# Spin matmuls in the PE stream: three fixed bursts around the layer norms and the expert loop replace the per-pair spin

A Trainium2 kernel in raw Bass, reviewed for correctness before it was run.

## The reference

~~~python
import numpy as np
import jax
import jax.numpy as jnp
def _softmax(x, axis=-1):
    return jax.nn.softmax(x, axis=axis)
def _gelu(x):
    return jax.nn.gelu(x, approximate=True)
def _silu(x):
    return jax.nn.silu(x)
def _sigmoid(x):
    return jax.nn.sigmoid(x)
def _layernorm(x, axis=-1, eps=1e-05):
    m = jnp.mean(x, axis=axis, keepdims=True)
    v = jnp.var(x, axis=axis, keepdims=True)
    return (x - m) / jnp.sqrt(v + eps)
def _scatter_add(tgt, idx, src, axis=0):
    return tgt.at[idx].add(src)
def _segment_sum(src, seg, n):
    return jax.ops.segment_sum(src, seg, n)
kernel_name = 'mk_audio_tower_d1_tok_audfeat256_r4_9af0e5'
def setup_inputs(seed: int=0):
    np.random.seed(seed)
    _w = jnp.asarray
    def _rec_inputs():
        import jax
        import jax.numpy as jnp
        _rk = jax.random.key(seed)
        x = -5.07413e-05 + 0.999912 * jax.random.normal(jax.random.fold_in(_rk, 1), (128, 125, 64), jnp.float32)
        return x
    x = _rec_inputs()
    def _L0_tok_setup():
        import jax, jax.numpy as jnp
        from jax import lax
        import numpy as np
        B, T, C, K, STRIDE = (16, 4000, 64, 5, 2)
        EPS = 0.001
        key = jax.random.key(seed)
        k0, k1, k2, k3 = jax.random.split(key, 4)
        x = jax.random.normal(k0, (B, T, C), dtype=jnp.float32)
        w = jax.random.normal(k1, (K, 1, C), dtype=jnp.float32) * 0.1
        b = jax.random.normal(k2, (C,), dtype=jnp.float32) * 0.01
        gamma = jnp.ones((C,), dtype=jnp.float32)
        beta = jnp.zeros((C,), dtype=jnp.float32)
        alpha = jnp.full((C,), 0.25, dtype=jnp.float32) + 0.01 * jax.random.normal(k3, (C,), dtype=jnp.float32)
        return {'x': x, 'w': w, 'b': b, 'gamma': gamma, 'beta': beta, 'alpha': alpha}
    _L0_tok_all = _L0_tok_setup()
    _L0_tok_in = {k: v for k, v in _L0_tok_all.items() if k in ('w', 'b', 'gamma', 'beta', 'alpha')}
    del _L0_tok_all
    def _L0_attn_setup():
        import jax, jax.numpy as jnp
        import numpy as np
        def phi_1(z):
            eps = 1e-12
            mask = jnp.abs(z) < eps
            z_safe = jnp.where(mask, eps, z)
            return jnp.where(mask, 1.0, jnp.expm1(z_safe) / z_safe)
        key = jax.random.key(seed)
        ks = jax.random.split(key, 4)
        B, L, Dm, N = (4, 512, 64, 16)
        u = jax.random.normal(ks[0], (B, L, Dm), dtype=jnp.float32)
        A_log = jnp.log(jnp.arange(1, N + 1, dtype=jnp.float32) * 0.1)
        D_param = jnp.ones((Dm,), jnp.float32)
        scale = jnp.ones((Dm,), jnp.float32)
        W_dt = jax.random.normal(ks[1], (Dm, Dm), dtype=jnp.float32) * 0.02
        b_dt = jnp.zeros((Dm,), jnp.float32)
        W_B = jax.random.normal(ks[2], (N, Dm), dtype=jnp.float32) * 0.02
        b_B = jnp.zeros((N,), jnp.float32)
        W_C = jax.random.normal(ks[3], (N, Dm), dtype=jnp.float32) * 0.02
        b_C = jnp.zeros((N,), jnp.float32)
        return dict(u=u, A_log=A_log, D_param=D_param, scale=scale, W_dt=W_dt, b_dt=b_dt, W_B=W_B, b_B=b_B, W_C=W_C, b_C=b_C)
    _L0_attn_all = _L0_attn_setup()
    _L0_attn_in = {k: v for k, v in _L0_attn_all.items() if k in ('A_log', 'D_param', 'scale', 'W_dt', 'b_dt', 'W_B', 'b_B', 'W_C', 'b_C')}
    del _L0_attn_all
    def _L0_ffn_setup():
        import jax, jax.numpy as jnp
        import numpy as np
        D_IN, D_HID, D_OUT = (64, 128, 64)
        N_EXPERTS, TOP_K = (64, 2)
        B, S = (8, 1024)
        key = jax.random.key(seed)
        ks = jax.random.split(key, 8)
        scale_in = 1.0 / np.sqrt(D_IN)
        scale_hid = 1.0 / np.sqrt(D_HID)
        return {'x': jax.random.normal(ks[0], (B, S, D_IN), dtype=jnp.float32), 'Wr': jax.random.uniform(ks[1], (D_IN, N_EXPERTS), jnp.float32, -scale_in, scale_in), 'br': jax.random.uniform(ks[2], (N_EXPERTS,), jnp.float32, -scale_in, scale_in), 'W1': jax.random.uniform(ks[3], (N_EXPERTS, D_IN, D_HID), jnp.float32, -scale_in, scale_in), 'b1': jax.random.uniform(ks[4], (N_EXPERTS, D_HID), jnp.float32, -scale_in, scale_in), 'W2': jax.random.uniform(ks[5], (N_EXPERTS, D_HID, D_OUT), jnp.float32, -scale_hid, scale_hid), 'b2': jax.random.uniform(ks[6], (N_EXPERTS, D_OUT), jnp.float32, -scale_hid, scale_hid)}
    _L0_ffn_all = _L0_ffn_setup()
    _L0_ffn_in = {k: v for k, v in _L0_ffn_all.items() if k in ('Wr', 'br', 'W1', 'b1', 'W2', 'b2')}
    del _L0_ffn_all
    return {'x': x, 'L0_tok_w': _L0_tok_in['w'], 'L0_tok_b': _L0_tok_in['b'], 'L0_tok_gamma': _L0_tok_in['gamma'], 'L0_tok_beta': _L0_tok_in['beta'], 'L0_tok_alpha': _L0_tok_in['alpha'], 'L0_attn_A_log': _L0_attn_in['A_log'], 'L0_attn_D_param': _L0_attn_in['D_param'], 'L0_attn_scale': _L0_attn_in['scale'], 'L0_attn_W_dt': _L0_attn_in['W_dt'], 'L0_attn_b_dt': _L0_attn_in['b_dt'], 'L0_attn_W_B': _L0_attn_in['W_B'], 'L0_attn_b_B': _L0_attn_in['b_B'], 'L0_attn_W_C': _L0_attn_in['W_C'], 'L0_attn_b_C': _L0_attn_in['b_C'], 'L0_ffn_Wr': _L0_ffn_in['Wr'], 'L0_ffn_br': _L0_ffn_in['br'], 'L0_ffn_W1': _L0_ffn_in['W1'], 'L0_ffn_b1': _L0_ffn_in['b1'], 'L0_ffn_W2': _L0_ffn_in['W2'], 'L0_ffn_b2': _L0_ffn_in['b2']}
def reference(x, L0_tok_w, L0_tok_b, L0_tok_gamma, L0_tok_beta, L0_tok_alpha, L0_attn_A_log, L0_attn_D_param, L0_attn_scale, L0_attn_W_dt, L0_attn_b_dt, L0_attn_W_B, L0_attn_b_B, L0_attn_W_C, L0_attn_b_C, L0_ffn_Wr, L0_ffn_br, L0_ffn_W1, L0_ffn_b1, L0_ffn_W2, L0_ffn_b2):
    import jax
    import jax.numpy as jnp
    def _L0_tok_ref(x, w, b, gamma, beta, alpha):
        import jax, jax.numpy as jnp
        from jax import lax
        import numpy as np
        B, T, C, K, STRIDE = (16, 4000, 64, 5, 2)
        EPS = 0.001
        y = lax.conv_general_dilated(x, w, window_strides=(STRIDE,), padding='SAME', dimension_numbers=('NWC', 'WIO', 'NWC'), feature_group_count=C) + b
        mean = jnp.mean(y, axis=(1, 2), keepdims=True)
        var = jnp.var(y, axis=(1, 2), keepdims=True)
        yn = (y - mean) * lax.rsqrt(var + EPS) * gamma + beta
        return jnp.where(yn > 0, yn, alpha * yn)
    def _L0_attn_ref(u, A_log, D_param, scale, W_dt, b_dt, W_B, b_B, W_C, b_C):
        import jax, jax.numpy as jnp
        import numpy as np
        def phi_1(z):
            eps = 1e-12
            mask = jnp.abs(z) < eps
            z_safe = jnp.where(mask, eps, z)
            return jnp.where(mask, 1.0, jnp.expm1(z_safe) / z_safe)
        B, L, Dm = u.shape
        N = A_log.shape[0]
        dt_input = u @ W_dt.T + b_dt
        B_vec = u @ W_B.T + b_B
        C_vec = u @ W_C.T + b_C
        dt = jax.nn.softplus(dt_input)
        A = -jnp.exp(A_log)
        dtA = dt[..., None] * A
        dA = jnp.exp(dtA)
        b = phi_1(dtA) * B_vec[:, :, None, :] * u[..., None]
        a_t = jnp.moveaxis(dA, 1, 0)
        b_t = jnp.moveaxis(b, 1, 0)
        h0 = jnp.zeros((B, Dm, N), u.dtype)
        def step(h, ab):
            a, bb = ab
            h = a * h + bb
            return (h, h)
        _, h_traj = jax.lax.scan(step, h0, (a_t, b_t))
        h_traj = jnp.moveaxis(h_traj, 0, 1)
        h_contrib = jnp.einsum('bln,bldn->bld', C_vec, h_traj)
        y_raw = h_contrib + D_param * u
        return y_raw * scale
    def _L0_ffn_ref(x, Wr, br, W1, b1, W2, b2):
        import jax, jax.numpy as jnp
        import numpy as np
        D_IN, D_HID, D_OUT = (64, 128, 64)
        N_EXPERTS, TOP_K = (64, 2)
        B, S = (8, 1024)
        Bx, Sx, D = x.shape
        xf = x.reshape(-1, D)
        T = xf.shape[0]
        E = Wr.shape[1]
        logits = xf @ Wr + br
        topk_logits, topk_idx = jax.lax.top_k(logits, TOP_K)
        gates = jax.nn.softmax(topk_logits, axis=1)
        combine = jnp.zeros((T, E), xf.dtype).at[jnp.arange(T)[:, None], topk_idx].add(gates)
        out = jnp.zeros((T, W2.shape[-1]), xf.dtype)
        for e in range(E):
            h = jax.nn.relu(xf @ W1[e] + b1[e])
            y = h @ W2[e] + b2[e]
            out = out + combine[:, e:e + 1] * y
        return out.reshape(Bx, Sx, -1)
    h = _L0_tok_ref(x, L0_tok_w, L0_tok_b, L0_tok_gamma, L0_tok_beta, L0_tok_alpha)
    h = h + _L0_attn_ref(_layernorm(h, axis=-1), L0_attn_A_log, L0_attn_D_param, L0_attn_scale, L0_attn_W_dt, L0_attn_b_dt, L0_attn_W_B, L0_attn_b_B, L0_attn_W_C, L0_attn_b_C)
    h = h + _L0_ffn_ref(_layernorm(h, axis=-1), L0_ffn_Wr, L0_ffn_br, L0_ffn_W1, L0_ffn_b1, L0_ffn_W2, L0_ffn_b2)
    return h
_drawn_inputs = setup_inputs
def setup_inputs(seed=0):
    import zlib
    import numpy as np
    out = dict(_drawn_inputs(seed))
    spreads = {'L0_tok_gamma': (1.0, 0.2),
     'L0_tok_beta': (0.0, 0.1),
     'L0_attn_D_param': (1.0, 0.2),
     'L0_attn_scale': (1.0, 0.2),
     'L0_attn_b_dt': (0.0, 0.8),
     'L0_attn_b_B': (0.0, 0.1),
     'L0_attn_b_C': (0.0, 0.1)}
    factors = {'L0_tok_alpha': 2.847, 'L0_attn_W_dt': 7.581, 'L0_ffn_b1': 5.021, 'L0_ffn_b2': 2.835}
    for name, (base, spread) in spreads.items():
        noise = np.random.default_rng([zlib.crc32(name.encode()), seed]).standard_normal(out[name].shape)
        drawn = base * np.exp(spread * noise) if base else spread * noise
        out[name] = jnp.asarray(drawn.astype(out[name].dtype))
    for name, factor in factors.items():
        out[name] = (out[name] * factor).astype(out[name].dtype)
    return out
~~~

## The kernel before

This version passed the check below.

Parts that the change does not touch are left out, as marked.

~~~python
from contextlib import ExitStack
import concourse.bass as bass
from concourse import mybir
F32 = mybir.dt.float32
BF16 = mybir.dt.bfloat16
I32 = mybir.dt.int32
U32 = mybir.dt.uint32
ALU = mybir.AluOpType
ACT = mybir.ActivationFunctionType
ET = mybir.EngineType
AX_X = mybir.AxisListType.X
P = 128
T_IN = 125
C = 64
TAPS = 5
L = 63
GL = 7
NG = L // GL
CHUNKS = 3
GPC = NG // CHUNKS
CL = GL * GPC
N = 16
S = L + 1
DC = 16
NDC = C // DC
U = DC * S
BANK = 512
E = 64
HID = 128
TOK = P * L
ROW = 68
TILES = L + E - 1
PAIRS = TILES // 2
UNIT = 3
EPS_GN = 0.001
EPS_LN = 1e-05
DT_MIN = 1e-19
DT_RESTART = 1e18
NPROJ = C + 2 * N
DVE_HC = (5, 13)
NV = len(DVE_HC)
NPL = N - NV
H_CR, HCV_CR, HCP_CR, ADD_CR, G_CR, H2_CR = 4, 1, 1, 2, 1, 1
RING = 4
WRING = 7
YRING = 4
WROW = HID + 2 * C + 1
def dve_upto(k):
    return sum(j in DVE_HC for j in range(k + 1)) - sum(j + N in DVE_HC for j in range(k + 1, 0))
def pool_upto(k):
    return k + 1 - dve_upto(k)
class Chain:
    def __init__(self, eng, sem, at=0):
        self.eng, self.sem, self.at = eng, sem, at
    def link(self, ins):
        ins.then_inc(self.sem, 1)
        self.at = self.at + 1
        self.eng.wait_ge(self.sem, self.at)
def build(nc, x, w, b, gamma, beta, alpha, A_log, D_param, scale, W_dt, b_dt, W_B, b_B, W_C, b_C,
          Wr, br, W1, b1, W2, b2, out):
    sorted_rows = [nc.dram_tensor(f"sorted_rows{k}", (TILES * P, C), F32, kind="Internal").ap() for k in range(2)]
    expert_out = [nc.dram_tensor(f"expert_out{k}", (TILES * P, C), F32, kind="Internal").ap() for k in range(2)]
    packed = nc.dram_tensor("packed", (E, P, WROW), F32, kind="Internal").ap()
    with ExitStack() as ctx:
        def sb(name, shape, dt=F32):
            return ctx.enter_context(nc.sbuf_tensor(name, shape, dt))
        def sem(name):
            return ctx.enter_context(nc.semaphore(name))
        XPAIRS = L + 2
        x_w1 = sb("x_w1", [P, XPAIRS * P])
        hg = sb("hg", [P, L, C])
        xp1 = sb("xp1", [P, L, ROW])
        dt_t = sb("dt_t", [P, C * S])
        xt = sb("xt", [P, XPAIRS * P])
        us_lg = sb("us_lg", [P, C * S])
        bc = sb("bc", [P, 2 * N, S])
        w_ring = sb("w_ring", [P, 4, U])
        hh_ring = sb("hh_ring", [P, 5, U])
        ident = sb("ident", [P, P])
        ident2 = sb("ident2", [P, C])
        ones = sb("ones", [P, P])
        tri = sb("tri", [P, P])
        spin = sb("spin", [P, BANK], BF16)
        wconv = sb("wconv", [P, 3, C])
        wcol = sb("wcol", [P, 3])
        wst = sb("wst", [NPROJ, C + 1])
        wcat = sb("wcat", [C + 1, NPROJ])
        wr = sb("wr", [C + 1, E])
        vecs = sb("vecs", [P, 6, C])
        a_log = sb("a_log", [P, N])
        a_exp = sb("a_exp", [P, 4, N])
        eps = sb("eps", [P, 3])
        stats = sb("stats", [P, NG, 6])
        gn = sb("gn", [P, 4])
        ln_s = sb("ln_s", [P, 4, CL])
        pad_rows = sb("pad_rows", [P, 2 * UNIT * C])
        mx = sb("mx", [P, L, 8])
        mi = sb("mi", [P, L, 8], U32)
        top = sb("top", [P, 7, L])
        iota_e = sb("iota_e", [P, E])
        iota_e_i = sb("iota_e_i", [P, E], I32)
        seg = sb("seg", [P, 3, CHUNKS, E])
        small = sb("small", [P, 7, E])
        small_i = sb("small_i", [P, E], I32)
        lstat = sb("lstat", [P, L, 6])
        lsm = sb("lsm", [P, 7, L])
        gate2 = sb("gate2", [P, L])
        slot_i = sb("slot_i", [P, 2, L], I32)
        tile_no_i = sb("tile_no_i", [P, 1], I32)
        tile_no = sb("tile_no", [P, 1])
        tile_e = sb("tile_e", [P, 2])
        te = sb("te", [1, 2 * P], I32)
        uT = xt[0:C + 1, 0:3 * GL * P].rearrange("p (k n) -> p k n", k=3)
        dt = dt_t[:, :]
        tmp = xt[:, 0:C * S]
        up = xt[:, C * S:2 * C * S]
        us3 = us_lg[:, :].rearrange("p (d s) -> p d s", s=S)
        logits = us_lg[:, 0:L * E].rearrange("p (l e) -> p l e", e=E)
        hh_flat = hh_ring[:, :, :].rearrange("p k n -> p (k n)")
        gtmp = hh_flat[:, 0:CL * C].rearrange("p (l d) -> p l d", d=C)
        mask = [v.rearrange("p (c e l) -> p c e l", c=CHUNKS, l=CL)
                for v in (hh_flat[:, 0:E * L], xt[:, C * S:C * S + E * L])]
        w_flat = w_ring[:, :, :].rearrange("p k n -> p (k n)")
        cen = w_flat[:, 0:2 * CL * C].rearrange("p (k l d) -> p k l d", k=2, d=C)
        sq = w_flat[:, 2 * CL * C:3 * CL * C].rearrange("p (l d) -> p l d", d=C)
        rank = [v.rearrange("p (c e l) -> p c e l", c=CHUNKS, l=CL) for v in (w_flat[:, 0:E * L], xt[:, 0:E * L])]
        o = WRING * 2 * WROW
        w_in = x_w1[:, 0:o].rearrange("p (k t n) -> p k t n", k=WRING, n=WROW)
        rows_in = x_w1[:, o:o + RING * UNIT * P].rearrange("p (k q n) -> p k q n", k=RING, n=P)
        o += RING * UNIT * P
        xT_e = x_w1[:, o:o + 2 * P].rearrange("p (k n) -> p k n", k=2)
        o += 2 * P
        hT_e = x_w1[:, o:o + 4 * P].rearrange("p (k t n) -> p k t n", k=2, n=P)
        o += 4 * P
        y_e = x_w1[:, o:o + YRING * 2 * C].rearrange("p (k t d) -> p k t d", k=YRING, d=C)
        y1 = xt[:, 0:L * C].rearrange("p (l d) -> p l d", d=C)
        y2 = xt[:, L * C:2 * L * C].rearrange("p (l d) -> p l d", d=C)
        ps = ctx.enter_context(nc.psum_tensor("ps", [P, 8, BANK], F32))
        def banks(a, n):
            return ps[:, a:a + n, :].rearrange("p k n -> p (k n)")
        s_x = [sem(f"s_x{g}") for g in range(NG)]
        s_settled = sem("s_settled")
        s_xready = sem("s_xready")
        s_vecs = sem("s_vecs")
        s_wcol = sem("s_wcol")
        s_wproj = sem("s_wproj")
        s_moew = sem("s_moew")
        s_pack = sem("s_pack")
        s_padw = sem("s_padw")
        s_zero = sem("s_zero")
        s_pool = sem("s_pool")
        s_ident = sem("s_ident")
        s_consts = sem("s_consts")
        s_spin = sem("s_spin")
        s_wconv = sem("s_wconv")
        s_xT = sem("s_xT")
        s_xTc = sem("s_xTc")
        s_conv = sem("s_conv")
        s_y = sem("s_y")
        s_wT = sem("s_wT")
        s_wcat = sem("s_wcat")
        s_dve = sem("s_dve")
        s_act = sem("s_act")
        s_gnvar = sem("s_gnvar")
        s_gnsd = sem("s_gnsd")
        s_cen = sem("s_cen")
        s_sq = sem("s_sq")
        s_var = sem("s_var")
        s_sd = sem("s_sd")
        s_ln = sem("s_ln")
        s_uT = sem("s_uT")
        s_uTc = sem("s_uTc")
        s_proj = sem("s_proj")
# ... lines 174 to 208 left out
        s_slot = sem("s_slot")
        s_disp = [sem(f"s_disp{k}") for k in range(2)]
        s_rows = [sem(f"s_rows{k}") for k in range(RING)]
        s_win = [sem(f"s_win{k}") for k in range(WRING)]
# ... lines 213 to 235 left out
        def _(sp):
# ... lines 237 to 261 left out
            sp.dma_start(packed[:, :, HID + C:HID + 2 * C], b2.unsqueeze(1).broadcast_to([E, P, C])).then_inc(s_pack, 16)
            sp.dma_start(packed[:, :, HID + 2 * C:WROW], b1.unsqueeze(2), allow_slow_non_contiguous=True).then_inc(s_pack, 16)
            def load_weights(h, q, es):
                n = h * PAIRS + q
# ... lines 266 to 269 left out
                    sp.dma_start(w_in[:, n % WRING, t, :], packed[bass.ds(es[t], 1), :, :].rearrange("a p n -> (a p) n")
                                 ).then_inc(s_win[n % WRING], 16)
            def load_rows(h, u):
                n = h * (PAIRS // UNIT) + u
                if n >= RING:
                    sp.wait_ge(s_rT, UNIT * (n - RING + 1))
                sp.dma_start(rows_in[:, n % RING], sorted_rows[h][u * (2 * UNIT * P):(u + 1) * (2 * UNIT * P), :].rearrange(
                    "(t p) r -> p t r", t=2 * UNIT)).then_inc(s_rows[n % RING], 16)
            sp.wait_ge(s_pack, 16 * 5)
            sp.wait_ge(s_xT, NG)
            units = PAIRS // UNIT
            u = 0
            for n in range(2 * PAIRS):
                h, q = n // PAIRS, n % PAIRS
                while n >= WRING and u <= (n - WRING + 2) // UNIT + 1 and u < 2 * units:
                    if u % units == 0:
                        sp.wait_ge(s_disp[u // units], 16 * L)
                    load_rows(u // units, u % units)
                    u = u + 1
                if q == 0:
                    sp.wait_ge(s_tei, h + 1)
                if q % 2 == 0:
                    es = experts(ET.SP, h * P + 2 * q)
                load_weights(h, q, es[2 * (q % 2):2 * (q % 2) + 2])
            for g in range(NG):
                sp.wait_ge(s_fin, g + 1)
                sp.dma_start(out[:, g * GL:(g + 1) * GL, :], hg[:, g * GL:(g + 1) * GL, :]
                             ).then_inc(s_out, 16)
            sp.wait_ge(s_out, 16 * NG)
        @block.gpsimd
        def _(pool):
            ch = Chain(pool, s_pool)
            ch.link(pool.memset(ident[:, :], 0.0))
            ch.link(pool.memset(ident2[:, :], 0.0))
            pool.affine_select(out=ident[:, :], in_=ident[:, :], compare_op=ALU.not_equal, fill=1.0, base=0,
                               pattern=[[-1, P]], channel_multiplier=1).then_inc(s_ident, 1)
            for s in range(2):
                ch.link(pool.affine_select(out=ident2[:, :], in_=ident2[:, :], compare_op=ALU.not_equal,
                                           fill=1.0, base=-C * s, pattern=[[-1, C]], channel_multiplier=1))
            ch.link(pool.memset(pad_rows[:, :], 0.0))
            ch.link(pool.memset(ones[:, :], 1.0))
            ch.link(pool.memset(tri[:, :], 1.0))
            ch.link(pool.affine_select(out=tri[:, :], in_=tri[:, :], compare_op=ALU.is_gt, fill=0.0, base=0,
                                       pattern=[[1, P]], channel_multiplier=-1))
            pool.iota(iota_e_i[:, :], [[1, E]], base=0, channel_multiplier=0).then_inc(s_consts, 1)
            pool.iota(tile_no_i[:, :], [[P, 1]], base=0, channel_multiplier=1).then_inc(s_consts, 1)
            pool.memset(us3[:, :, 0:1], 0.0).then_inc(s_consts, 1)
            pool.memset(spin[:, :], 1.0).then_inc(s_spin, 1)
            scale_b = vecs[:, 5, :].unsqueeze(2).broadcast_to([P, C, CL])
            pool.wait_ge(s_vecs, 16 * 6)
            for c in range(CHUNKS):
                pool.wait_ge(s_ln, c + 1)
                pool.tensor_tensor(us3[:, :, 1 + c * CL:1 + (c + 1) * CL],
                                   xp1[:, c * CL:(c + 1) * CL, 0:C].rearrange("p l d -> p d l"),
                                   scale_b, ALU.mult).then_inc(s_us, 1)
            up3 = up.rearrange("p (d s) -> p d s", s=S)
            def make_w(c, k):
                if k == 0:
                    pool.wait_ge(s_up, c + 1)
                pool.wait_ge(s_h, c * N + k + 1)
                settle(pool)
                pool.tensor_tensor(w_ring[:, k % 4, :].rearrange("p (d s) -> p d s", s=S),
                                   up3[:, bass.ds(c * DC, DC), :],
                                   bc[:, k:k + 1, :].broadcast_to([P, DC, S]), ALU.mult).then_inc(s_w, 1)
            def chunk(c, last):
                pool.wait_ge(s_add, c * (N + 1) + ADD_CR)
                settle(pool)
                pool.tensor_tensor(hh_ring[:, 4, :].rearrange("p (d s) -> p d s", s=S),
                                   us3[:, bass.ds(c * DC, DC), :],
                                   vecs[:, 4, bass.ds(c * DC, DC)].unsqueeze(2).broadcast_to([P, DC, S]),
                                   ALU.mult).then_inc(s_skip, 1)
                for k in range(N):
                    if k + 2 < N:
                        make_w(c, k + 2)
                    elif not last:
                        make_w(c + 1, k + 2 - N)
                    if k not in DVE_HC:
                        pool.wait_ge(s_h, c * N + k + 1 + H_CR)
                        pool.wait_ge(s_add, c * (N + 1) + k + ADD_CR)
                        pool.tensor_tensor(hc_buf(k), h_buf(k),
                                           bc[:, N + k:N + k + 1, :].broadcast_to([P, DC, S]),
                                           ALU.mult).then_inc(s_hcp, 1)
            pool.wait_ge(s_bdiv, 1)
            pool.wait_ge(s_us, CHUNKS)
            make_w(0, 0)
            make_w(0, 1)
            with pool.Fori(0, NDC - 1) as c:
                chunk(c, False)
            chunk(NDC - 1, True)
            pool.wait_ge(s_padw, 32)
            for k in range(2):
                for l in range(L):
                    if l % GL == 0:
                        if k == 0:
                            pool.wait_ge(s_ln2, l // GL + 1)
                        pool.wait_ge(s_slot, NG * k + l // GL + 1)
                    pool.indirect_dma_start(
                        out=sorted_rows[k], out_offset=bass.IndirectOffsetOnAxis(ap=slot_i[:, k, l:l + 1], axis=0),
                        in_=xp1[:, l, 0:C], in_offset=None).then_inc(s_disp[k], 16)
            for k, y in enumerate((y1, y2)):
                for j in range(YRING):
                    pool.wait_ge(s_st[j], 16 * (((k + 1) * PAIRS + YRING - 1 - j) // YRING))
                for l in range(L):
                    pool.indirect_dma_start(
                        out=y[:, l, :], out_offset=None, in_=expert_out[k],
                        in_offset=bass.IndirectOffsetOnAxis(ap=slot_i[:, k, l:l + 1], axis=0)
                    ).then_inc(s_yl[k][l // GL], 16)
        @block.tensor
        def _(pe):
            def x_transposes(g, k):
                pe.wait_ge(s_xready, g + 1)
                t = banks(2 * k, 2)
                for j in range(GL):
                    last = pe.transpose(t[:, j * P:(j + 1) * P],
                                        x_w1[:, (GL * g + 1 + j) * P:(GL * g + 2 + j) * P], ident[:, :])
                last.then_inc(s_xT, 1)
            def conv(g, k):
                o = ps[:, 6 + [0, 1, 0][k], :]
                for j in range(GL + 2):
                    lo, hi = max(j - 2, 0), min(j, GL - 1)
                    m = lo - (j - 2)
                    last = pe.matmul(o[:, lo * C:(hi + 1) * C], xt[:, (GL * g + j) * P:(GL * g + j + 1) * P],
                                     wconv[:, m:m + hi - lo + 1, :],
                                     start=(j == 0), stop=(j == GL + 1), skip_group_check=True)
                last.then_inc(s_conv, 1)
            pe.wait_ge(s_ident, 1)
            pe.wait_ge(s_zero, 4)
            x_transposes(0, 0)
            x_transposes(1, 1)
            pe.wait_ge(s_wconv, 3)
            for g in range(NG):
                k = g % GPC
                if g < NG - 2:
                    if g > 0:
                        pe.wait_ge(s_xTc, g)
                    x_transposes(g + 2, (k + 2) % 3)
                pe.wait_ge(s_xTc, min(g + 2, NG))
                if g > 0:
                    pe.wait_ge(s_y, g)
                conv(g, k)
            pe.wait_ge(s_wproj, 16 * 6)
            pe.transpose(ps[0:C + 1, 0, 0:NPROJ], wst[:, :], ident[0:NPROJ, 0:NPROJ]).then_inc(s_wT, 1)
            pe.wait_ge(s_wcat, 1)
            pe.wait_ge(s_y, NG)
            for c in range(CHUNKS):
                pe.wait_ge(s_ln, c + 1)
                if c > 0:
                    pe.wait_ge(s_uTc, GPC * c)
                for k in range(GPC):
                    if c > 0 and k + 1 < GPC:
                        pe.wait_ge(s_projc, GPC * (c - 1) + k + 2)
                    t = banks(2 * k, 2)
                    for j in range(GL):
                        last = pe.transpose(t[0:C + 1, j * P:(j + 1) * P],
                                            xp1[:, (GPC * c + k) * GL + j, 0:C + 1], ident[:, :])
                    last.then_inc(s_uT, 1)
                for k in range(GPC):
                    pe.wait_ge(s_uTc, GPC * c + k + 1)
                    g = GPC * c + k
                    if c > 0:
                        pe.wait_ge(s_projc, g - GPC + 1)
                    t = banks((2 * k + 6) % 8, 2)
                    for j in range(GL):
                        last = pe.matmul(t[:, j * P:j * P + NPROJ], uT[:, k, j * P:(j + 1) * P], wcat[:, :],
                                         start=True, stop=True)
                    last.then_inc(s_proj, 1)
            pe.wait_ge(s_projc, NG)
            with pe.Fori(0, NDC) as c:
                pe.wait_ge(s_h2, c + H2_CR)
                half = DC // 2
                for k in range(-1, N):
                    if k < 0:
                        pe.wait_ge(s_skip, c + 1)
                    elif k in DVE_HC:
                        pe.wait_ge(s_hcv, c * NV + dve_upto(k) + HCV_CR)
                    else:
                        pe.wait_ge(s_hcp, c * NPL + pool_upto(k) + HCP_CR)
                    buf = 4 if k < 0 else 2 + k % 2
                    for i in range(2):
                        last = pe.matmul(ps[:, i, :], ident[:, :], hh_ring[:, buf, i * BANK:(i + 1) * BANK],
                                         start=(k < 0), stop=(k == N - 1), skip_group_check=True)
                    last.then_inc(s_add, 1)
                    if k < 0:
                        for i in range(2):
                            pe.matmul(ps[:, i, :].rearrange("p (d s) -> p d s", s=S)[:, :, 1:S], ident[:, :],
                                      hg[:, :, bass.ds(c * DC + i * half, half)].rearrange("p l d -> p d l"),
                                      start=False, stop=False, skip_group_check=True)
            pe.wait_ge(s_moew, 16 * 2)
            pe.wait_ge(s_h2, NDC + H2_CR)
            def logits_of(g):
                pe.wait_ge(s_uTc, NG + g + 1)
                if g >= 2:
                    pe.wait_ge(s_lgc, g - 1)
                for j in range(GL):
                    last = pe.matmul(ps[:, 6 + g % 2, j * E:(j + 1) * E], uT[:, g % GPC, j * P:(j + 1) * P], wr[:, :],
                                     start=True, stop=True)
                last.then_inc(s_lg, 1)
            for g in range(NG):
                pe.wait_ge(s_ln2, g + 1)
                if g >= GPC:
                    pe.wait_ge(s_uTc, NG + g - GPC + 1)
                t = banks(2 * (g % GPC), 2)
                for j in range(GL):
                    last = pe.transpose(t[0:C + 1, j * P:(j + 1) * P], xp1[:, g * GL + j, 0:C + 1], ident[:, :])
                last.then_inc(s_uT, 1)
                if g > 0:
                    logits_of(g - 1)
            logits_of(NG - 1)
            for k in range(2):
                pe.wait_ge(s_cnt, k + 1)
                pe.wait_ge(s_uTc, 2 * NG)
                pe.matmul(ps[:, 0, 0:E], ones[:, :], small[:, 0, :], start=True, stop=True).then_inc(s_tot, 1)
                pe.matmul(ps[:, 1, 0:E], tri[:, :], small[:, 0, :], start=True, stop=True).then_inc(s_tot, 1)
                pe.wait_ge(s_te, k + 1)
                pe.transpose(ps[0:1, 2, 0:P], tile_e[:, k:k + 1], ident[:, :]).then_inc(s_teT, 1)
            pe.wait_ge(s_tei, 2)
            def rows_T(n):
                u = n // UNIT
                pe.wait_ge(s_rows[u % RING], 16 * (u // RING + 1))
                if n >= 2:
                    pe.wait_ge(s_rTc, n - 1)
                pe.transpose(ps[:, n % 2, 0:P], rows_in[:, u % RING, n % UNIT, :], ident[:, :]).then_inc(s_rT, 1)
            def hidden(n):
                pe.wait_ge(s_win[n % WRING], 32 * (n // WRING + 1))
                pe.wait_ge(s_rTc, n + 1)
                if n >= 2:
                    pe.wait_ge(s_reluA, n - 1)
                    pe.wait_ge(s_reluB, n - 1)
                for t in range(2):
                    last = pe.matmul(ps[:, 2 + 2 * (n % 2) + t, 0:P], w_in[t * C:(t + 1) * C, n % WRING, t, 0:HID],
                                     xT_e[t * C:(t + 1) * C, n % 2, :], start=True, stop=True)
                last.then_inc(s_hid, 1)
            def outputs(n):
                pe.wait_ge(s_reluA, n + 1)
                pe.wait_ge(s_reluB, n + 1)
                if n >= 2:
                    pe.wait_ge(s_yb, n - 1)
                pe.matmul(ps[:, 6 + n % 2, P:BANK], spin[:, 0:P], spin[:, P:BANK], start=True, stop=True)
                for t in range(2):
                    last = pe.matmul(ps[:, 6 + n % 2, t * C:(t + 1) * C], hT_e[:, n % 2, t, :],
                                     w_in[:, n % WRING, t, HID:HID + C], start=True, stop=True)
                last.then_inc(s_yps, 1)
            pe.wait_ge(s_spin, 1)
            rows_T(0)
            rows_T(1)
            hidden(0)
            for n in range(2 * PAIRS):
                if n + 2 < 2 * PAIRS:
                    rows_T(n + 2)
                if n + 1 < 2 * PAIRS:
                    hidden(n + 1)
                outputs(n)
        @block.scalar
        def _(act):
            act.dma_start(wcol[C:P, 1:2], w[3, 0, :].rearrange("(c a) -> c a", a=1)).then_inc(s_wcol, 16)
            act.dma_start(wcol[0:C, 1:2], w[2, 0, :].rearrange("(c a) -> c a", a=1)).then_inc(s_wcol, 16)
            act.dma_start(wcol[C:P, 2:3], w[1, 0, :].rearrange("(c a) -> c a", a=1)).then_inc(s_wcol, 16)
            act.dma_start(wcol[0:C, 2:3], w[0, 0, :].rearrange("(c a) -> c a", a=1)).then_inc(s_wcol, 16)
            for i, v in enumerate((b, gamma, beta, alpha, D_param, scale)):
                act.dma_start(vecs[:, i, :], v.rearrange("(a c) -> a c", a=1).broadcast_to([P, C])
                              ).then_inc(s_vecs, 16)
            act.dma_start(a_log[:, :], A_log.rearrange("(a c) -> a c", a=1).broadcast_to([P, N])
                          ).then_inc(s_aexp, 16)
            with act.Fori(0, CHUNKS) as c:
                for k in range(GPC):
                    g = GPC * c + k
                    act.wait_ge(s_xT, g + 1)
                    settle(act)
                    act.activation(xt[:, bass.ds((GL * g + 1) * P, GL * P)], banks(2 * k, 2)[:, 0:GL * P],
                                   ACT.Copy).then_inc(s_xTc, 1)
            act.wait_ge(s_wT, 1)
            act.activation(wcat[:, :], ps[0:C + 1, 0, 0:NPROJ], ACT.Copy).then_inc(s_wcat, 1)
            act.wait_ge(s_gnvar, 1)
            act.activation(gn[:, 2:3], gn[:, 1:2], ACT.Sqrt, bias=eps[:, 0:1]).then_inc(s_gnsd, 1)
            def square(n):
                act.wait_ge(s_cen, n + 1)
                if n > 0:
                    act.wait_ge(s_var, n)
                act.activation(sq, cen[:, n % 2], ACT.Square).then_inc(s_sq, 1)
            def deviation(n):
                act.wait_ge(s_var, n + 1)
                act.activation(ln_s[:, 2, :], ln_s[:, 1, :], ACT.Sqrt, scale=1.0 / C, bias=eps[:, 1:2]
                               ).then_inc(s_sd, 1)
            def uT_copies(n):
                for k in range(GPC):
                    act.wait_ge(s_uT, GPC * n + k + 1)
                    act.activation(uT[:, k, :], banks(2 * k, 2)[0:C + 1, 0:GL * P], ACT.Copy
                                   ).then_inc(s_uTc, 1)
            for n in range(CHUNKS):
                square(n)
                if n > 0:
                    uT_copies(n - 1)
                deviation(n)
            uT_copies(CHUNKS - 1)
            act.wait_ge(s_aexp, 16)
            act.activation(a_exp[:, 0, :], a_log[:, :], ACT.Exp).then_inc(s_acols, 1)
            act.wait_ge(s_projc, NG)
            ch = Chain(act, s_act)
            parts = [[v[:, c * U:(c + 1) * U] for v in (tmp, dt, up)] for c in range(NDC)]
            for t, d, r in parts:
                ch.link(act.activation(t, d, ACT.Abs))
                ch.link(act.activation(t, t, ACT.Exp, scale=-1.0))
            for t, d, r in parts:
                act.activation(t, t, ACT.Ln, bias=eps[:, 2:3]).then_inc(s_lnp, 1)
            for c, (t, d, r) in enumerate(parts):
                act.wait_ge(s_dt, c + 1)
                ch.link(act.activation(t, d, ACT.Ln))
            for t, d, r in parts:
                act.activation(r, t, ACT.Exp, scale=-1.0).then_inc(s_r0, 1)
            act.wait_ge(s_acols, 4)
            def sum_out(c):
                act.wait_ge(s_add, (c + 1) * (N + 1) + ADD_CR)
                settle(act)
                act.activation(hg[:, :, bass.ds(c * DC, DC)].rearrange("p l d -> p d l"),
                               banks(0, 2).rearrange("p (d s) -> p d s", s=S)[:, :, 1:S], ACT.Copy
                               ).then_inc(s_h2, 1)
            def exps(c, behind):
                for k in range(N):
                    d = dt[:, bass.ds(c * U, U)]
                    act.wait_ge(s_g, c * N + k + G_CR)
                    settle(act)
                    act.activation(banks(6, 2), d, ACT.Tanh, scale=a_exp[:, 2, k:k + 1]).then_inc(s_th, 1)
                    act.wait_ge(s_h, c * N + k - 1 + H_CR)
                    settle(act)
                    act.activation(banks(2 + 2 * (k % 2), 2), d, ACT.Exp, scale=a_exp[:, 1, k:k + 1]
                                   ).then_inc(s_dA, 1)
                    if k == 2 and behind:
                        sum_out(c - 1)
            exps(0, False)
            with act.Fori(1, NDC) as c:
                exps(c, True)
            sum_out(NDC - 1)
            def std(c):
                span = slice(CL * c, CL * (c + 1))
                act.wait_ge(s_stat, c + 1)
                act.activation(lsm[:, 4, span], lsm[:, 3, span], ACT.Sqrt, scale=1.0 / C, bias=eps[:, 1:2]
                               ).then_inc(s_std, 1)
            def norm(g):
                act.wait_ge(s_nmr, g // GPC + 1)
                for l in range(GL * g, GL * (g + 1)):
                    last = act.activation(xp1[:, l, 0:C], hg[:, l, :], ACT.Identity, scale=lsm[:, 5, l:l + 1],
                                          bias=lsm[:, 6, l:l + 1])
                last.then_inc(s_ln2, 1)
            def uT2_copy(g):
                act.wait_ge(s_uT, NG + g + 1)
                if g >= GPC:
                    act.wait_ge(s_lg, g - GPC + 1)
                act.activation(uT[:, g % GPC, :], banks(2 * (g % GPC), 2)[0:C + 1, 0:GL * P], ACT.Copy
                               ).then_inc(s_uTc, 1)
            def logits_copy(g):
                act.wait_ge(s_lg, g + 1)
                act.activation(logits[:, GL * g:GL * (g + 1), :],
                               ps[:, 6 + g % 2, 0:GL * E].rearrange("p (l n) -> p l n", n=E), ACT.Copy
                               ).then_inc(s_lgc, 1)
            std(0)
            norm(0)
            for g in range(NG + 1):
                if g % GPC == 0 and g // GPC + 1 < CHUNKS:
                    std(g // GPC + 1)
                if g + 1 < NG:
                    norm(g + 1)
                if g < NG:
                    uT2_copy(g)
                if g > 0:
                    logits_copy(g - 1)
            act.wait_ge(s_ediff, 1)
            act.activation(top[:, 1, :], top[:, 0, :], ACT.Exp).then_inc(s_eexp, 1)
            def xT_copy(n):
                act.wait_ge(s_rT, n + 1)
                if n >= 2:
                    act.wait_ge(s_hid, n - 1)
                act.activation(xT_e[:, n % 2, :], ps[:, n % 2, 0:P], ACT.Copy).then_inc(s_rTc, 1)
            def relu_A(n):
                act.wait_ge(s_win[n % WRING], 32 * (n // WRING + 1))
                act.wait_ge(s_hid, n + 1)
                if n >= 2:
                    act.wait_ge(s_yps, n - 1)
                act.activation(hT_e[:, n % 2, 0, :], ps[:, 2 + 2 * (n % 2), 0:P], ACT.Relu,
                               bias=w_in[:, n % WRING, 0, HID + 2 * C:WROW]).then_inc(s_reluA, 1)
            def store(n):
# ... lines 650 to 665 left out
        def _(dve):
# ... lines 667 to 688 left out
            with dve.Fori(0, CHUNKS) as c:
                for k in range(GPC):
                    g = GPC * c + k
                    dve.wait_ge(s_conv, g + 1)
                    y = hg[:, bass.ds(GL * g, GL), :]
                    dve.tensor_tensor(y, ps[:, 6 + [0, 1, 0][k], 0:GL * C].rearrange("p (l d) -> p l d", d=C),
                                      vecs[:, 0:1, :].broadcast_to([P, GL, C]), ALU.add).then_inc(s_y, 1)
                    dve.wait_ge(s_y, g + 1)
# ... lines 697 to 804 left out
            with dve.Fori(0, NDC - 1) as c:
                ssm_chunk(c, False)
            ssm_chunk(NDC - 1, True)
            dve.wait_ge(s_h2, NDC + H2_CR)
            dve.wait_ge(s_consts, 3)
# ... lines 810 to 861 left out
            def place(k):
# ... lines 863 to 872 left out
                dve.wait_ge(s_tot, 2 * k + 2)
                ch.link(dve.tensor_scalar(small_i[:, :], ps[:, 0, 0:E], float(P - 1), None, ALU.add))
                ch.link(dve.tensor_scalar(small_i[:, :], small_i[:, :], P.bit_length() - 1, None,
                                          ALU.logical_shift_right))
                ch.link(dve.tensor_copy(tiles, small_i[:, :]))
                ch.link(dve.tensor_tensor_scan(ends, tiles, zero, 0.0, ALU.add, ALU.add))
                ch.link(dve.tensor_tensor(before, ends, tiles, ALU.subtract))
                ch.link(dve.scalar_tensor_tensor(out=before, in0=before, scalar=float(P), in1=ps[:, 1, 0:E],
                                                 op0=ALU.mult, op1=ALU.add))
                ch.link(dve.scalar_tensor_tensor(out=base, in0=base, scalar=-1.0,
# ... lines 883 to 894 left out
                dve.wait_ge(s_teT, k + 1)
                dve.tensor_scalar(te[:, k * P:(k + 1) * P], ps[0:1, 2, 0:P], float(E - 1), None, ALU.min
                                  ).then_inc(s_tei, 1)
                dve.wait_ge(s_slot, NG * (k + 1))
# ... lines 899 to 909 left out
            def relu_B(n):
                dve.wait_ge(s_win[n % WRING], 32 * (n // WRING + 1))
                dve.wait_ge(s_hid, n + 1)
                if n >= 2:
                    dve.wait_ge(s_yps, n - 1)
                dve.tensor_scalar(hT_e[:, n % 2, 1, :], ps[:, 3 + 2 * (n % 2), 0:P],
                                  w_in[:, n % WRING, 1, HID + 2 * C:WROW], 0.0, ALU.add, ALU.max
                                  ).then_inc(s_reluB, 1)
            def biased(n):
# ... lines 919 to 921 left out
                dve.wait_ge(s_yps, n + 1)
                dve.tensor_tensor(y_e[:, k], ps[:, 6 + n % 2, 0:2 * C].rearrange("p (t d) -> p t d", d=C),
                                  w_in[:, n % WRING, :, HID + C:HID + 2 * C], ALU.add).then_inc(s_yb, 1)
            relu_B(0)
# ... lines 926 to 941 left out
_INS = ["x", "L0_tok_w", "L0_tok_b", "L0_tok_gamma", "L0_tok_beta", "L0_tok_alpha", "L0_attn_A_log",
# ... lines 943 to 945 left out
def kernel(**inputs):
# ... lines 947 to 952 left out
    for name in _INS:
        a = _np.ascontiguousarray(inputs[name])
        arrays[f"in_{name}"] = a
        args.append(nc.dram_tensor(f"in_{name}", a.shape, _mybir.dt.from_np(a.dtype), kind="ExternalInput").ap())
    args.append(nc.dram_tensor("out_dram", (P, L, C), F32, kind="ExternalOutput").ap())
# ... lines 958 to 961 left out
~~~

## The change

The change keeps the PE array busy in the stretches where it would otherwise idle, so that its clock gate is open when real work arrives. A helper `keep_busy` issues back-to-back bf16 matmuls on the constant `spin` tile into a PSUM bank that nothing is using. It runs 80 times before the first layer norm's transposes, 40 times after the state-space scan, and 20 times just before the expert loop. The last burst starts when all but six of the first dispatch DMAs have landed, and the spin matmul inside `outputs` is dropped.

~~~diff
--- before.py
+++ after.py
@@ -44,8 +44,9 @@
 RING = 4
 WRING = 7
 YRING = 4
 WROW = HID + 2 * C + 1
+SPIN_LN1, SPIN_LN2, SPIN_LOOP, SPIN_AHEAD = 80, 40, 20, 6
 def dve_upto(k):
     return sum(j in DVE_HC for j in range(k + 1)) - sum(j + N in DVE_HC for j in range(k + 1, 0))
 def pool_upto(k):
     return k + 1 - dve_upto(k)
@@ -391,9 +392,13 @@
                     last = pe.matmul(o[:, lo * C:(hi + 1) * C], xt[:, (GL * g + j) * P:(GL * g + j + 1) * P],
                                      wconv[:, m:m + hi - lo + 1, :],
                                      start=(j == 0), stop=(j == GL + 1), skip_group_check=True)
                 last.then_inc(s_conv, 1)
+            def keep_busy(bank, times):
+                for _ in range(times):
+                    pe.matmul(ps[:, bank, :], spin[:, 0:P], spin[:, :], start=True, stop=True)
             pe.wait_ge(s_ident, 1)
+            pe.wait_ge(s_spin, 1)
             pe.wait_ge(s_zero, 4)
             x_transposes(0, 0)
             x_transposes(1, 1)
             pe.wait_ge(s_wconv, 3)
@@ -410,8 +415,9 @@
             pe.wait_ge(s_wproj, 16 * 6)
             pe.transpose(ps[0:C + 1, 0, 0:NPROJ], wst[:, :], ident[0:NPROJ, 0:NPROJ]).then_inc(s_wT, 1)
             pe.wait_ge(s_wcat, 1)
             pe.wait_ge(s_y, NG)
+            keep_busy(7, SPIN_LN1)
             for c in range(CHUNKS):
                 pe.wait_ge(s_ln, c + 1)
                 if c > 0:
                     pe.wait_ge(s_uTc, GPC * c)
@@ -453,8 +459,9 @@
                         for i in range(2):
                             pe.matmul(ps[:, i, :].rearrange("p (d s) -> p d s", s=S)[:, :, 1:S], ident[:, :],
                                       hg[:, :, bass.ds(c * DC + i * half, half)].rearrange("p l d -> p d l"),
                                       start=False, stop=False, skip_group_check=True)
+            keep_busy(6, SPIN_LN2)
             pe.wait_ge(s_moew, 16 * 2)
             pe.wait_ge(s_h2, NDC + H2_CR)
             def logits_of(g):
                 pe.wait_ge(s_uTc, NG + g + 1)
@@ -503,14 +510,14 @@
                 pe.wait_ge(s_reluA, n + 1)
                 pe.wait_ge(s_reluB, n + 1)
                 if n >= 2:
                     pe.wait_ge(s_yb, n - 1)
-                pe.matmul(ps[:, 6 + n % 2, P:BANK], spin[:, 0:P], spin[:, P:BANK], start=True, stop=True)
                 for t in range(2):
                     last = pe.matmul(ps[:, 6 + n % 2, t * C:(t + 1) * C], hT_e[:, n % 2, t, :],
                                      w_in[:, n % WRING, t, HID:HID + C], start=True, stop=True)
                 last.then_inc(s_yps, 1)
-            pe.wait_ge(s_spin, 1)
+            pe.wait_ge(s_disp[0], 16 * (L - SPIN_AHEAD))
+            keep_busy(7, SPIN_LOOP)
             rows_T(0)
             rows_T(1)
             hidden(0)
             for n in range(2 * PAIRS):
~~~

## The check

The check is the build for the chip, then a run in the instruction-level simulator with its race detector on. The run must end, and the outputs must be finite and agree with the reference within bounds. The ways it can end:

A. it passes
B. a data race: two accesses to the same memory (SBUF, PSUM or DRAM) that nothing orders, a PSUM bank conflict among them
C. a semaphore race: a wait that different increments can meet, or an increment or clear that is not ordered with a wait and can change what the wait sees
D. deadlock or hang: instructions wait on each other for ever, whether the build finds the cycle, the simulator stops, or the run times out
E. NaN or inf turns up in an output or on the way
F. wrong values: finite, but they differ from the reference by more than the check allows
G. a read of memory that was never written or still holds another tile's data, or an access out of bounds
H. the build refuses the kernel: no space, an operand or instruction that the hardware rules do not allow, or a check of the builder such as low-precision accumulation
I. the chip stops the program with an error

## The review, before the run

**`spin` operand.** Pool writes it once with `pool.memset(spin[:, :], 1.0).then_inc(s_spin, 1)`. PE now waits for `s_spin` at the top, before any burst. Everything Pool does ahead of that memset waits only on its own chain, so the earlier wait cannot form a cycle. The operands are bf16, [128,128] against [128,512], with a 512-column fp32 output: one full bank, legal. The values are 128.0, so finite.

**Burst 1, bank 7.** Earlier users are the convolutions (`6 + [0, 1, 0][k]`), which DVE reads and acknowledges with `s_y`. PE has passed `pe.wait_ge(s_y, NG)`. The next writer is the projection with `k = 0` in banks 6 and 7, also on PE and later in program order. Its readers wait for `s_proj`. ACT's early copies read banks 0 to 5. Safe.

**Burst 2, bank 6.** This is the Tanh buffer, `banks(6, 2)`, and the burst comes before the `s_h2` wait, so it needs its own proof.
- The last loop trip waits for `s_hcp` at 3·14 + 14 + 1 = 57, which is every Pool product plus its credit.
- Pool's last product waited for `s_h` at 48 + 16 + 4 = 68, which is every scan plus its credits.
- Each scan needs the DVE product that read Tanh, so the last reader of bank 6 is ordered before the burst.
- The pending `sum_out(NDC - 1)` reads banks 0 and 1 only, and the next use of bank 6 is `logits_of(0)` on PE. Safe.

**Burst 3, bank 7.** The last reader is `logits_copy(7)`. `logits_of(8)` waits only for `s_lgc` at 7, but the routing that raises `s_cnt` and `s_tei` needs all the logits, and PE waits for `s_tei` at 2 first. The next writer is `outputs(1)`. Safe.

**Removed spin in `outputs`.** It wrote columns 128 to 511. `biased` reads columns 0 to 127 only, and both output matmuls have `start=True`. No read loses its writer.

**Deadlock.** SP already needs `s_disp[0]` at 16·63 before it loads rows, and PE already needs those rows. The new wait is weaker and adds no cycle.

**The new wait on `s_disp[0]`.** `pe.wait_ge(s_disp[0], 16 * (L - SPIN_AHEAD))` asks for 16·57 = 912 of a final 1008. Pool issues 63 indirect DMAs on this one semaphore, each `.then_inc(s_disp[k], 16)`. Pool's waits there are on `s_ln2` and `s_slot`, never on the completion of an earlier dispatch. Many of the 63 can therefore be in flight together.

The Trainium skill's DMA page says a DMA's sixteen increments come from engines that finish independently. It also says that DMAs sharing a semaphore can fill each other's counts, and that a common queue does not order them. So 912 may be met by the first 57 transfers, by another 57, or by parts of all 63. The value names no definite set of completions.

The visible DMA waits elsewhere avoid this. They ask for the full total (`16 * L`, `16 * NG`, `16 * 6`) or use one semaphore per ring slot or group (`s_rows`, `s_win`, `s_yl[k][l // GL]`). This is the only visible wait that stops partway through concurrent increments.

No data depends on it: the burst touches only `spin` and bank 7, and `rows_T` still goes through `s_rows`, behind SP's full wait. The output would be right. A detector that checks semaphores themselves should still object, unless it takes transfers on Pool's queue as completing in order. This line deserves the least trust.

Chances: A 0.22, B 0.04, C 0.68, D 0.02, E 0.005, F 0.01, G 0.01, H 0.01, I 0.005.

Forecast: C.

## The result

The version failed with a semaphore race.

~~~text
SemaphoreRace: PE (I-4143) waits for semaphore $177 s_disp0 >= 912, which can be met by Pool (I-2615) (incremented it to 16), Pool (I-2618) (incremented it to 32), Pool (I-2621) (incremented it to 48), Pool (I-2624) (incremented it to 64), Pool (I-2627) (incremented it to 80), Pool (I-2630) (incremented it to 96), Pool (I-2633) (incremented it to 112), Pool (I-2638) (incremented it to 128), Pool (I-2641) (incremented it to 144), Pool (I-2644) (incremented it to 160), Pool (I-2647) (incremented it to 176), Pool (I-2650) (incremented it to 192), Pool (I-2653) (incremented it to 208), Pool (I-2656) (incremented it to 224), Pool (I-2661) (incremented it to 240), Pool (I-2664) (incremented it to 256), Pool (I-2667) (incremented it to 272), Pool (I-2670) (incremented it to 288), Pool (I-2673) (incremented it to 304), Pool (I-2676) (incremented it to 320), Pool (I-2679) (incremented it to 336), Pool (I-2684) (incremented it to 352), Pool (I-2687) (incremented it to 368), Pool (I-2690) (incremented it to 384), Pool (I-2693) (incremented it to 400), Pool (I-2696) (incremented it to 416), Pool (I-2699) (incremented it to 432), Pool (I-2702) (incremented it to 448), Pool (I-2707) (incremented it to 464), Pool (I-2710) (incremented it to 480), Pool (I-2713) (incremented it to 496), Pool (I-2 [cut]
~~~

## The repair

A later version passed the same check. Against the failing version:

~~~diff
--- before.py
+++ after.py
@@ -147,18 +147,19 @@
         s_wproj = sem("s_wproj")
         s_moew = sem("s_moew")
         s_pack = sem("s_pack")
         s_padw = sem("s_padw")
         s_zero = sem("s_zero")
         s_pool = sem("s_pool")
         s_ident = sem("s_ident")
         s_consts = sem("s_consts")
         s_spin = sem("s_spin")
+        s_near = sem("s_near")
         s_wconv = sem("s_wconv")
         s_xT = sem("s_xT")
         s_xTc = sem("s_xTc")
         s_conv = sem("s_conv")
         s_y = sem("s_y")
         s_wT = sem("s_wT")
         s_wcat = sem("s_wcat")
         s_dve = sem("s_dve")
         s_act = sem("s_act")
@@ -361,18 +362,20 @@
             for k in range(2):
                 for l in range(L):
                     if l % GL == 0:
                         if k == 0:
                             pool.wait_ge(s_ln2, l // GL + 1)
                         pool.wait_ge(s_slot, NG * k + l // GL + 1)
                     pool.indirect_dma_start(
                         out=sorted_rows[k], out_offset=bass.IndirectOffsetOnAxis(ap=slot_i[:, k, l:l + 1], axis=0),
                         in_=xp1[:, l, 0:C], in_offset=None).then_inc(s_disp[k], 16)
+                    if k == 0 and l == L - SPIN_AHEAD:
+                        pool.sem_inc(s_near, 1)
             for k, y in enumerate((y1, y2)):
                 for j in range(YRING):
                     pool.wait_ge(s_st[j], 16 * (((k + 1) * PAIRS + YRING - 1 - j) // YRING))
                 for l in range(L):
                     pool.indirect_dma_start(
                         out=y[:, l, :], out_offset=None, in_=expert_out[k],
                         in_offset=bass.IndirectOffsetOnAxis(ap=slot_i[:, k, l:l + 1], axis=0)
                     ).then_inc(s_yl[k][l // GL], 16)
         @block.tensor
@@ -509,19 +512,19 @@
             def outputs(n):
                 pe.wait_ge(s_reluA, n + 1)
                 pe.wait_ge(s_reluB, n + 1)
                 if n >= 2:
                     pe.wait_ge(s_yb, n - 1)
                 for t in range(2):
                     last = pe.matmul(ps[:, 6 + n % 2, t * C:(t + 1) * C], hT_e[:, n % 2, t, :],
                                      w_in[:, n % WRING, t, HID:HID + C], start=True, stop=True)
                 last.then_inc(s_yps, 1)
-            pe.wait_ge(s_disp[0], 16 * (L - SPIN_AHEAD))
+            pe.wait_ge(s_near, 1)
             keep_busy(7, SPIN_LOOP)
             rows_T(0)
             rows_T(1)
             hidden(0)
             for n in range(2 * PAIRS):
                 if n + 2 < 2 * PAIRS:
                     rows_T(n + 2)
                 if n + 1 < 2 * PAIRS:
                     hidden(n + 1)
~~~

## Which parts matter

Each of these was run through the same check:

- only the part of the repair at lines 156 to 156 (from `s_wconv = sem("s_wconv")`) of the failing version: failed with a semaphore race, as before
- the repair without its part at lines 370 to 370 (from `for k, y in enumerate((y1, y2)):`) of the failing version: deadlocked ("DeadlockException: Deadlock detected! / simulate(): machine quiescent with 43 timeline(s) still parked — deadlock: /   core 0 I-209: parked on SemWait { wait: SyncWait { sync_type: semaphore, id: 196, ant_name: Some("s_yps"), wait_mode: sem_ge_imm, wait_value: Some(1), wait_reg: None }, receive_overhead_ns: 0 }")
- the repair without its part at lines 518 to 518 (from `pe.wait_ge(s_disp[0], 16 * (L - SPIN_AHEAD))`) of the failing version: failed with a semaphore race, as before

## Why

The fault is one line in the PE stream: `pe.wait_ge(s_disp[0], 16 * (L - SPIN_AHEAD))`. With `L = 63` and `SPIN_AHEAD = 6` it waits for 16·57 = 912.

The increments come from Pool's dispatch loop. For `k = 0` it issues 63 indirect DMAs, each ending in `.then_inc(s_disp[k], 16)`, for a total of 1008. Pool waits there only on `s_ln2` and `s_slot`, once per group of `GL = 7`. It never waits for an earlier dispatch to land, so many of the transfers can be in flight together.

The numbering in the message fits this loop. The instructions raising the count to 16, 32 and so on to 112 are three apart. The one raising it to 128 is five after its predecessor, where the second group adds two more waits.

The Trainium skill's DMA page says that the engines of a DMA finish independently, and that transfers sharing a semaphore can fill each other's counts. The wait at 912 therefore names no definite set: the first 57 transfers, another 57, or parts of all 63 can meet it. That is the message's "which can be met by", followed by a long list of Pool instructions. SP's wait at `16 * L` on the same semaphore existed in the version that passed. It needs every increment, so it has only one set.

The repair adds `s_near`. Pool raises it once, with `pool.sem_inc(s_near, 1)` at `k == 0 and l == L - SPIN_AHEAD`, that is at `l = 57`, just after the 58th dispatch is issued. PE waits for `s_near` at 1. One increment and one wait leave a single way to meet it, so the race is gone, not hidden.

The meaning has changed, though. The old wait asked for 57 transfers' worth of landed increments, while the new one follows the issue of the 58th and says nothing about landing. That suffices because the burst reads only `spin` and writes bank 7. The rows still reach PE through `s_rows`, behind SP's wait for all 63.

The runs of parts settle what each line does:
- The declaration of `s_near` alone leaves the race, since the old wait remains.
- The repair without the changed wait also leaves the race. Replacing that wait is what removes it.
- The repair without the increment deadlocks. PE's `pe.wait_ge(s_near, 1)` stands ahead of `rows_T(0)`, `hidden(0)` and `outputs`, where `last.then_inc(s_yps, 1)` is. Nothing raises `s_near`, so `s_yps` stays at 0. The printed waiter wants `s_yps` at 1, behind PE's stop.

The earlier `s_spin` wait, the bursts `SPIN_LN1` and `SPIN_LN2`, and the removal of the spin matmul in `outputs` are untouched by the repair, which passed. They have nothing to do with the failure.

The evidence leaves some points open. The message is cut, so it does not show whether all 63 instructions are listed. The checker's exact rule is not printed. The engine behind the parked I-209 is not named, and some code that may wait on `s_yps` is left out. Waiting for the full `16 * L` in PE should also be free of the race, at the cost of the head start (not run).

## On a chip

By the code, wrong output would not be expected on a chip: only timing would vary, because the burst touches only `spin` and bank 7 and the rows still pass SP's full wait. The same pattern guarding data could be harmful, since the Trainium skill's DMA page reports stale data on trn2 when in-flight DMAs share a semaphore and the wait counts only part of their increments. No chip run is shown.

## The review in hindsight

The review named the right line and chose the right letter. The deciding step was the comparison of 912 with 1008 together with the observation that Pool's waits are "on `s_ln2` and `s_slot`, never on the completion of an earlier dispatch". From that it concluded that "The value names no definite set of completions", which is what the tool's list says.

It also kept two questions apart: whether any data depends on the wait, and whether the wait itself is well defined. Finding that "The output would be right" did not lead it to forecast a pass.

It left one point open, whether the detector would take Pool's transfers as completing in order. The run closed that point: it does not accept such an order here. The checks of banks 6 and 7 and of the removed spin agree with the repaired version, which keeps those parts and passes.

## What to carry to other kernels

When a change adds a wait on a DMA semaphore, compare the waited value with the total of the increments that can have been issued by then. A value partway through concurrent increments names no definite transfers, and the check rejected it here although no data depends on it. If only a timing hint is wanted, use a separate semaphore with one increment at a known place in the issuing engine's stream, and remember that it marks issue and not landing. Add the increment and the wait together, since the wait alone deadlocked here.
